# A change to a kernel

A Trainium2 kernel in raw Bass for eight cores. Each change is traced through the code before it is run; then its result is given, and at the end why.

## The inputs

From the reference program:

~~~python
kernel_name = 'mk_prb_d1_jaxref_4096_d99dc6'
def setup_inputs(seed: int = 0):
    np.random.seed(seed)
    _w = jnp.asarray
    def _L0_attn_setup():
        import jax, jax.numpy as jnp
        import numpy as np
        import math
        NUM_HEADS = 32
        HEAD_DIM = 128
        HIDDEN = NUM_HEADS * HEAD_DIM
        BATCH = 2
        SEQ = 2048
        def _alibi_slopes(n_heads):
            closest_pow2 = 2 ** math.floor(math.log2(n_heads))
            base = 2.0 ** (-2.0 ** (-(math.log2(closest_pow2) - 3)))
            slopes = [base ** i for i in range(1, closest_pow2 + 1)]
            if closest_pow2 != n_heads:
                extra_base = 2.0 ** (-2.0 ** (-(math.log2(2 * closest_pow2) - 3)))
                n_extra = min(closest_pow2, n_heads - closest_pow2)
                slopes += [extra_base ** i for i in range(1, 2 * n_extra + 1, 2)]
            return jnp.asarray(slopes, dtype=jnp.float32)
        key = jax.random.key(seed)
        k1, k2, k3, k4 = jax.random.split(key, 4)
        hidden_states = jax.random.normal(k1, (BATCH, SEQ, HIDDEN), dtype=jnp.float32)
        Wq = jax.random.normal(k2, (HIDDEN, HIDDEN), dtype=jnp.float32) * 0.02
        Wkv = jax.random.normal(k3, (HIDDEN, 2 * HEAD_DIM), dtype=jnp.float32) * 0.02
        Wo = jax.random.normal(k4, (HIDDEN, HIDDEN), dtype=jnp.float32) * 0.02
        return {'hidden_states': hidden_states, 'Wq': Wq, 'Wkv': Wkv, 'Wo': Wo}
    _L0_attn_in = _L0_attn_setup()
    def _L0_ffn_setup():
        import jax, jax.numpy as jnp
        import numpy as np
        BLOCK = 32
        key = jax.random.key(seed)
        k1, k2, k3 = jax.random.split(key, 3)
        B, S, I, O = (2, 2048, 4096, 4096)
        A = jax.random.normal(k1, (B, S, I), dtype=jnp.float32)
        w_q = jax.random.randint(k2, (O, I), 0, 255, dtype=jnp.int32)
        scales = jax.random.uniform(k3, (O, I // BLOCK), dtype=jnp.float32) * 0.05
        return {'A': A, 'w_q': w_q, 'scales': scales}
    _L0_ffn_in = _L0_ffn_setup()
    _d = {
        "L0_attn_hidden_states": _L0_attn_in["hidden_states"],
        "L0_attn_Wq": _L0_attn_in["Wq"],
        "L0_attn_Wkv": _L0_attn_in["Wkv"],
        "L0_attn_Wo": _L0_attn_in["Wo"],
        "L0_ffn_w_q": _L0_ffn_in["w_q"],
        "L0_ffn_scales": _L0_ffn_in["scales"],
    }
    _x0 = _d["L0_attn_hidden_states"]
    _d["L0_attn_hidden_states"] = jax.random.normal(jax.random.fold_in(jax.random.key(seed), 1), (4, 2048, 4096), dtype=_x0.dtype)
    del _x0
    return _d
~~~

## The kernel

This version passes the check below. Parts that the changes do not touch are left out, as marked.

~~~python
import math
from contextlib import ExitStack
import numpy as np
import concourse.bass as bass
import concourse.mybir as mybir
from concourse.bass_utils import run_bass_kernel_spmd
F32 = mybir.dt.float32
BF16 = mybir.dt.bfloat16
I32 = mybir.dt.int32
AF = mybir.ActivationFunctionType
ALU = mybir.AluOpType
B, S, D = 4, 2048, 4096
NH, HD = 32, 128
NT = 16
ATT_SCALE = 1.0 / math.sqrt(HD)
RING = 5
UPFRONT = 4
ESLOTS = 8
LAG = 2
SPAN_MAX = 54.0
UNDERFLOW = 104.0
def _alibi_slopes(n_heads):
    cp2 = 2 ** math.floor(math.log2(n_heads))
    base = 2.0 ** (-2.0 ** (-(math.log2(cp2) - 3)))
    slopes = [base ** i for i in range(1, cp2 + 1)]
    if cp2 != n_heads:
        eb = 2.0 ** (-2.0 ** (-(math.log2(2 * cp2) - 3)))
        ne = min(cp2, n_heads - cp2)
        slopes += [eb ** i for i in range(1, 2 * ne + 1, 2)]
    return np.asarray(slopes, dtype=np.float64)
SLOPES = _alibi_slopes(NH)
def chrono_q(half, j):
    return 2 * j + half
def chrono_k(half, kb):
    return 2 * kb + half if kb < 8 else (2 * (kb - 8) - 1 + half) % NT
def perm_chrono_blocks(half):
    return [chrono_k(half, kb) for kb in range(NT)]
# ... lines 38 to 49 left out
    units, tiles, segs = [], [], []
    n_mask = 0
# ... lines 52 to 92 left out
UNITS, TILES, SEGS = attention_plan()
NTILES = len(TILES)
NSEG = len(SEGS)
def build_bias(half):
    out = np.zeros((128, NSEG), dtype=np.float64)
    p = np.arange(128, dtype=np.float64)
    for n, (h, r, kb, a, b) in enumerate(SEGS):
        w = q_tile_blocks(h)
        j0 = 4 * r + a // w * w
        shift = chrono_q(half, j0) * 128 + (2 * (w - 1) + 1) * 64 - 0.5
        ck = chrono_k(half, kb)
        if ck > chrono_q(half, 4 * r + b - 1):
            out[:, n] = -30000.0
        else:
            out[:, n] = SLOPES[h] * (ck * 128 + p - shift)
    return out.astype(np.float32)
def build_masks():
    return np.triu(np.ones((128, 128), dtype=np.float32))
SEMS = ("xld00", "xld01", "xld10", "xld11", "xld20", "xld21", "bias", "masks", "ident", "wkv", "panel2", "ring0", "ring1", "ring2", "ring3", "ring4",
        "xt0", "xt1", "sc0", "sc1", "sc2", "out0", "out1",
        "ones", "eps", "bn", "std", "rcp", "xn", "xtr", "xev", "kvmm", "kvev", "vtr", "vtev",
        "q0mm", "q0ev", "qmm", "qev", "smm", "exp", "mask", "av", "rec", "norm", "deq", "fmm", "omm", "oev")
def build_nc():
    nc = bass.Bass("TRN2", target_bir_lowering=False)
    x_d = nc.dram_tensor("x", [S, D], F32, kind="ExternalInput").ap()
    xt_d = nc.dram_tensor("xt", [D, 1024], F32, kind="ExternalInput").ap()
    wq_d = nc.dram_tensor("wq", [NH, 128, D], F32, kind="ExternalInput").ap()
    wkv_d = nc.dram_tensor("wkv", [128, 2 * D], F32, kind="ExternalInput").ap()
    wo_d = nc.dram_tensor("wo", [32, 128, D], F32, kind="ExternalInput").ap()
    wqi_d = nc.dram_tensor("wqi", [32, 128, D], I32, kind="ExternalInput").ap()
    scales_d = nc.dram_tensor("scales", [32, 128, 128], F32, kind="ExternalInput").ap()
    ident_d = nc.dram_tensor("ident", [128, 128], F32, kind="ExternalInput").ap()
    masks_d = nc.dram_tensor("masks", [128, 128], F32, kind="ExternalInput").ap()
    bias_d = nc.dram_tensor("bias", [128, NSEG], F32, kind="ExternalInput").ap()
    out_d = nc.dram_tensor("out", [D, 1024], F32, kind="ExternalOutput").ap()
    with ExitStack() as stk:
        en = stk.enter_context
        sem = {k: en(nc.semaphore(k)) for k in SEMS}
        xnt = en(nc.sbuf_tensor("xnt", [128, 32 * 1024], BF16))
        kt = en(nc.sbuf_tensor("kt", [128, NT * 128], BF16))
        vt = en(nc.sbuf_tensor("vt", [128, NT * 128], BF16))
        ident = en(nc.sbuf_tensor("ident_s", [128, 128], BF16))
        ones = en(nc.sbuf_tensor("ones_s", [128, 128], BF16))
        masks = en(nc.sbuf_tensor("masks_s", [128, 128], BF16))
        bias = en(nc.sbuf_tensor("bias_s", [128, NSEG], F32))
        scl = en(nc.sbuf_tensor("scl", [128, 3 * 128], F32))
        ring = [en(nc.sbuf_tensor(f"ring{i}_s", [128, D], BF16)) for i in range(2)]
        st1 = ExitStack()
        en1 = st1.enter_context
        en1(nc.sbuf_tensor("qat_first", [128, UPFRONT * 1024], BF16))
        xn_tm = en1(nc.sbuf_tensor("xn_tm", [128, 2 * 2048], BF16))
        xnt_o = en1(nc.sbuf_tensor("xnt_o", [128, 2 * 32 * 256], BF16))
        wkv = en1(nc.sbuf_tensor("wkv_s", [128, 2 * D], BF16))
        xblk = en1(nc.sbuf_tensor("xblk", [128, 3 * D], F32))
        vtmp = en1(nc.sbuf_tensor("vtmp", [128, 256], BF16))
        lnst = en1(nc.sbuf_tensor("lnst", [128, 2 * 48], F32))
        lnag = en1(nc.sbuf_tensor("lnag", [128, 4], F32))
        lnsd = en1(nc.sbuf_tensor("lnsd", [128, 4], F32))
        eps = en1(nc.sbuf_tensor("eps_s", [128, 1], F32))
        psA_tr = en1(nc.psum_tensor("psA_tr", [128, 2048], BF16))
        psA_k = en1(nc.psum_tensor("psA_k", [128, 512], F32))
        psA_v = en1(nc.psum_tensor("psA_v", [128, 512], F32))
        psA_vt = en1(nc.psum_tensor("psA_vt", [128, 1024], BF16))
        st1.close()
        qat = en(nc.sbuf_tensor("qat", [128, NH * 1024], BF16))
        ring += [en(nc.sbuf_tensor(f"ring{i}_s", [128, D], BF16)) for i in range(2, RING)]
        st2 = ExitStack()
        en2 = st2.enter_context
        expb = en2(nc.sbuf_tensor("expb", [128, ESLOTS * 512], BF16))
        recb = en2(nc.sbuf_tensor("recb", [128, 512], F32))
        ps_sc = en2(nc.psum_tensor("ps_sc", [128, 1024], F32))
        ps_av = en2(nc.psum_tensor("ps_av", [128, 1024], F32))
        ps_sum = en2(nc.psum_tensor("ps_sum", [128, 1024], F32))
        ps_q = en2(nc.psum_tensor("ps_q", [128, 1024], F32))
        st2.close()
        xt = en(nc.sbuf_tensor("xt_s", [128, 2 * 1024], F32))
        outst = en(nc.sbuf_tensor("outst", [128, 2 * 1024], F32))
        ps_o = en(nc.psum_tensor("ps_o", [128, 4 * 1024], F32))
        def panel_source(n):
            if n < 32:
                return wq_d[n]
            return (wqi_d if n % 2 == 0 else wo_d)[(n - 32) // 2]
        def ring_slot(n):
            return n if n < 2 else (n - 3) % RING
        def ring_landed(n):
            if n == 2:
                return sem["panel2"], 16
            k = ring_slot(n)
            return sem[f"ring{k}"], 16 if n < 2 else ((n - 3) // RING + 1 + (k < 2)) * 16
        def panel(n):
            return xnt_o[:, 8192:8192 + D] if n == 2 else ring[ring_slot(n)][:]
        stage_jobs = {
# ... lines 185 to 217 left out
        q0_jobs = [j for j in all_jobs if j[0] == "q"]
        kv_order = [j[1] for j in all_jobs if j[0] == "kv"]
        assert kv_order == [j[1] for j in all_jobs if j[0] == "vt"]
        def q0_count(h):
            return max(n for n, j in enumerate(q0_jobs) if j[1] == h) + 1
        def sync_program(e):
            for t in range(NT):
                for f in range(2):
                    if t >= 3:
                        e.wait_ge(sem["xn"], 2 * (t - 3) + f + 1)
                    e.dma_start(out=xblk[:, t % 3 * D + f * 2048:t % 3 * D + (f + 1) * 2048],
                                in_=x_d[t * 128:(t + 1) * 128, f * 2048:(f + 1) * 2048]).then_inc(
                                    sem[f"xld{t % 3}{f}"], 16)
            e.dma_start(out=bias[:], in_=bias_d).then_inc(sem["bias"], 16)
            for ob in range(3):
                e.dma_start(out=scl[:, ob * 128:(ob + 1) * 128], in_=scales_d[ob]).then_inc(sem[f"sc{ob}"], 16)
            e.wait_ge(sem["norm"], 64)
            e.wait_ge(sem["av"], NTILES)
            for ob in range(2):
                e.dma_start(out=xt[:, ob * 1024:(ob + 1) * 1024],
                            in_=xt_d[ob * 128:(ob + 1) * 128, :]).then_inc(sem[f"xt{ob}"], 16)
            for ob in range(32):
                e.wait_ge(sem["oev"], 2 * ob + 2)
                b = ob % 2
                e.dma_start(out=out_d[ob * 128:(ob + 1) * 128, :],
                            in_=outst[:, b * 1024:(b + 1) * 1024]).then_inc(sem[f"out{b}"], 16)
                if ob + 3 < 32:
                    e.wait_ge(sem["deq"], ob + 1)
                    e.dma_start(out=scl[:, ob % 3 * 128:(ob % 3 + 1) * 128],
                                in_=scales_d[ob + 3]).then_inc(sem[f"sc{ob % 3}"], 16)
                if ob + 2 < 32:
                    e.dma_start(out=xt[:, b * 1024:(b + 1) * 1024],
                                in_=xt_d[(ob + 2) * 128:(ob + 3) * 128, :]).then_inc(sem[f"xt{b}"], 16)
            for b in range(2):
                e.wait_ge(sem[f"out{b}"], 16 * 16)
        def gpsimd_program(e):
            e.memset(eps[:], 1e-5).then_inc(sem["eps"], 1)
            e.memset(ones[:], 1.0).then_inc(sem["ones"], 1)
            e.dma_start(out=ident[:], in_=ident_d).then_inc(sem["ident"], 16)
            e.wait_ge(sem["xld11"], 16)
            e.dma_start(out=panel(0), in_=panel_source(0)).then_inc(sem["ring0"], 16)
            e.wait_ge(sem["xld01"], 2 * 16)
            e.dma_start(out=panel(1), in_=panel_source(1)).then_inc(sem["ring1"], 16)
            e.wait_ge(sem["xld21"], 2 * 16)
            e.dma_start(out=panel(2), in_=panel_source(2)).then_inc(sem["panel2"], 16)
            e.wait_ge(sem["q0mm"], q0_count(0))
            e.dma_start(out=panel(3), in_=panel_source(3)).then_inc(ring_landed(3)[0], 16)
            e.wait_ge(sem["xld21"], 3 * 16)
            e.dma_start(out=wkv[:], in_=wkv_d).then_inc(sem["wkv"], 16)
            e.dma_start(out=masks[:], in_=masks_d).then_inc(sem["masks"], 16)
            e.wait_ge(sem["xld01"], 5 * 16)
            for n in range(4, 96):
                if n == 4:
                    e.wait_ge(sem["q0mm"], q0_count(1))
                elif n == 5:
                    e.wait_ge(sem["xn"], 32)
                elif n >= 8:
                    m = n - RING
                    if m < UPFRONT:
                        e.wait_ge(sem["q0mm"], q0_count(m))
                    elif m < 32:
                        e.wait_ge(sem["qmm"], 2 * (m - UPFRONT + 1))
                    elif m % 2 == 0:
                        e.wait_ge(sem["fmm"], (m - 32) // 2 + 1)
                    else:
                        e.wait_ge(sem["omm"], 2 * ((m - 32) // 2 + 1))
                e.dma_start(out=panel(n), in_=panel_source(n)).then_inc(ring_landed(n)[0], 16)
        def vector_program(e):
            def statistics(t, c0, c1):
                b3, b2 = t % 3, t % 2
                if c0 == 0:
                    if t >= 2:
                        e.wait_ge(sem["rcp"], t - 1)
                for c in range(c0, c1):
                    if c % 4 == 0:
                        e.wait_ge(sem[f"xld{b3}{c // 4}"], (t // 3 + 1) * 16)
                    ins = e.bn_stats(lnst[:, b2 * 48 + c * 6:b2 * 48 + (c + 1) * 6],
                                     xblk[:, b3 * D + c * 512:b3 * D + (c + 1) * 512])
                if c1 == 8:
                    ins.then_inc(sem["bn"], 1)
                    e.wait_ge(sem["bn"], 2 * t + 1)
                    if t >= 2:
                        e.wait_ge(sem["xn"], 2 * (t - 1))
                    e.bn_aggr(lnag[:, 2 * b2:2 * b2 + 2], lnst[:, b2 * 48:(b2 + 1) * 48]).then_inc(sem["bn"], 1)
# ... lines 302 to 304 left out
            def apply(t):
                e.wait_ge(sem["rcp"], t + 1)
                for f in range(2):
                    hb = 2 * t + f
                    if hb >= 2:
                        e.wait_ge(sem["xtr"], 2 * (hb - 1))
                    e.tensor_scalar(xn_tm[:, f * 2048:(f + 1) * 2048],
                                    xblk[:, t % 3 * D + f * 2048:t % 3 * D + (f + 1) * 2048],
                                    lnag[:, t % 2 * 2:t % 2 * 2 + 1], lnsd[:, 2 + t % 2:3 + t % 2],
                                    ALU.subtract, ALU.mult).then_inc(sem["xn"], 1)
# ... lines 315 to 326 left out
            def reciprocal_part(u, k):
                b = u % 2
                if k == 0:
                    e.wait_ge(sem["av"], UNITS[u]["last"] + 1)
                    if u >= 1:
                        e.wait_ge(sem["norm"], u)
                e.reciprocal(recb[:, k * 128:(k + 1) * 128],
                             ps_sum[:, b * 512 + k * 128:b * 512 + (k + 1) * 128]).then_inc(sem["rec"], 1)
            def normalize(u):
                b, c0 = u % 2, UNITS[u]["h"] * 1024 + UNITS[u]["r"] * 512
                e.wait_ge(sem["rec"], 4 * (u + 1))
                e.tensor_tensor(qat[:, c0:c0 + 512], ps_av[:, b * 512:(b + 1) * 512], recb[:],
                                ALU.mult).then_inc(sem["norm"], 1)
            def mask_tile(t):
                e.wait_ge(sem["exp"], t["T"] + 1)
                c0 = t["T"] % ESLOTS * 512 + t["diag"] * 128
                e.tensor_tensor(expb[:, c0:c0 + 128], expb[:, c0:c0 + 128], masks[:],
                                ALU.mult).then_inc(sem["mask"], 1)
            def dequant(ob):
                n = 32 + 2 * ob
                e.wait_ge(*ring_landed(n))
                e.wait_ge(sem[f"sc{ob % 3}"], (ob // 3 + 1) * 16)
                w = panel(n).rearrange("p (t c) -> p t c", c=128)
                s = bass.AP(scl, ob % 3 * 128, [[3 * 128, 128], [0, 32], [1, 128]])
                e.scalar_tensor_tensor(w, w, 128.0, s, ALU.subtract, ALU.mult).then_inc(sem["deq"], 1)
            e.wait_ge(sem["masks"], 16)
            for unit in UNITS:
                u = unit["u"]
                masked = [t for t in TILES[unit["first"]:unit["last"] + 1] if t["diag"] is not None]
                done = 0 if u >= 1 else 5
                for t in masked:
                    while done < min(t["T"] - unit["first"] - LAG, 5):
                        if done < 4:
                            reciprocal_part(u - 1, done)
                        else:
                            normalize(u - 1)
                        done += 1
                    mask_tile(t)
                while done < 5:
                    if done < 4:
                        reciprocal_part(u - 1, done)
                    else:
                        normalize(u - 1)
                    done += 1
                if u in (61, 63):
                    dequant((u - 61) // 2)
            for k in range(4):
                reciprocal_part(63, k)
            normalize(63)
            for ob in range(32):
                b = ob % 2
                e.wait_ge(sem[f"xt{b}"], (ob // 2 + 1) * 16)
                if ob >= 2:
                    e.wait_ge(sem[f"out{b}"], (ob // 2) * 16)
                for c in range(2):
                    e.wait_ge(sem["omm"], 2 * ob + c + 1)
                    p0 = (ob % 4) * 1024 + c * 512
                    e.tensor_tensor(outst[:, b * 1024 + c * 512:b * 1024 + (c + 1) * 512], ps_o[:, p0:p0 + 512],
                                    xt[:, b * 1024 + c * 512:b * 1024 + (c + 1) * 512],
                                    ALU.add).then_inc(sem["oev"], 1)
                if ob + 2 < 32:
                    dequant(ob + 2)
        def scalar_program(e):
            def kv_evac(pair):
                i = kv_order.index(pair)
                e.wait_ge(sem["kvmm"], i + 1)
                e.copy(kt[:, pair * 256:(pair + 1) * 256], psA_k[:, 0:256])
                if i >= 1:
                    e.wait_ge(sem["vtr"], i)
                e.copy(vtmp[:], psA_v[:, 0:256]).then_inc(sem["kvev"], 1)
            def v_evac(pair):
                e.wait_ge(sem["vtr"], kv_order.index(pair) + 1)
                e.copy(vt[:, pair * 256:(pair + 1) * 256], psA_vt[:, 0:256]).then_inc(sem["vtev"], 1)
            def root(t):
                e.wait_ge(sem["bn"], 2 * t + 2)
# ... lines 402 to 407 left out
                e.wait_ge(sem["q0mm"], n + 1)
                e.mul(qat[:, h * 1024 + pair * 256:h * 1024 + (pair + pairs) * 256],
                      ps_q[:, n % 2 * 512:n % 2 * 512 + pairs * 256], ATT_SCALE).then_inc(sem["q0ev"], 1)
            def stage_evacs(t, g):
                for job, _, after in stage_share(t, g):
                    if after == job_matmuls(job):
                        if job[0] == "kv":
                            kv_evac(job[1])
                        elif job[0] == "vt":
                            v_evac(job[1])
                        else:
                            q0_evac(job)
# ... lines 420 to 424 left out
                    e.wait_ge(sem["q0mm"], q0_count(2))
# ... lines 426 to 441 left out
            def q_evac(n):
                e.wait_ge(sem["qmm"], n + 1)
                h, c = UPFRONT + n // 2, n % 2
                e.mul(qat[:, h * 1024 + c * 512:h * 1024 + (c + 1) * 512], ps_q[:, c * 512:(c + 1) * 512],
                      ATT_SCALE).then_inc(sem["qev"], 1)
            e.wait_ge(sem["bias"], 16)
            for t in TILES:
                T = t["T"]
                e.wait_ge(sem["smm"], T + 1)
                if T >= ESLOTS:
                    e.wait_ge(sem["av"], T + 1 - ESLOTS)
                for a, b, col in t["segs"]:
                    ins = e.activation(expb[:, T % ESLOTS * 512 + a * 128:T % ESLOTS * 512 + b * 128],
                                       ps_sc[:, T % 2 * 512 + a * 128:T % 2 * 512 + b * 128], AF.Exp,
                                       bias=bias[:, col:col + 1])
                ins.then_inc(sem["exp"], 1)
                for n in q_done_after(T):
                    q_evac(n)
        first_tile = [min(t["T"] for t in TILES if t["h"] == h) for h in range(NH)]
        spare = [sum(0.259 + 0.107 * (b - a) for a, b, _ in t["segs"]) * 1.8 - 0.162 * (t["hi"] - t["lo"])
                 for t in TILES]
        q_done = [0]
        for t in TILES:
            T, h = t["T"], t["h"]
            even = 64 * (NH - UPFRONT) * sum(max(v, 0) for v in spare[:T + 1]) / sum(max(v, 0) for v in spare)
            due = 64 * (NH - UPFRONT)
            if h + 1 < NH:
                part = (T + 1 - first_tile[h]) / (first_tile[h + 1] - first_tile[h])
                due = 64 * max(h + 1 - UPFRONT + part, 0)
            q_done.append(int(min(max(even, due), 64 * (NH - UPFRONT))))
        def q_share(T):
            return range(q_done[T], q_done[T + 1])
        def q_done_after(T):
            return [m // 32 for m in q_share(T) if m % 32 == 31]
        def tensor_program(e):
            def x_transpose(t, g):
                gid = t * 4 + g
                e.wait_ge(sem["xn"], 2 * t + g // 2 + 1)
                if gid >= 2:
                    e.wait_ge(sem["xev"], gid - 1)
                for i in range(8):
                    c0 = (g * 8 + i) * 128
                    ins = e.transpose(psA_tr[:, g % 2 * 1024 + i * 128:g % 2 * 1024 + (i + 1) * 128],
                                      xn_tm[:, c0:c0 + 128], ident[:])
                ins.then_inc(sem["xtr"], 1)
            def kv_project(pair, a, b):
                if a == 0:
# ... lines 489 to 510 left out
                        e.wait_ge(sem["q0ev"], n - 1)
# ... lines 512 to 516 left out
                    ins.then_inc(sem["q0mm"], 1)
            def stage_matmuls(t, g):
                for job, a, b in stage_share(t, g):
                    if job[0] == "kv":
                        kv_project(job[1], a, b)
                    elif job[0] == "vt":
                        v_transpose(job[1])
                    else:
                        q0_project(job, a, b)
            def v_transpose(pair):
# ... lines 527 to 530 left out
                for i in range(2):
                    ins = e.transpose(psA_vt[:, i * 128:(i + 1) * 128], vtmp[:, i * 128:(i + 1) * 128], ident[:])
                ins.then_inc(sem["vtr"], 1)
            e.wait_ge(sem["ident"], 16)
            for t in range(NT):
# ... lines 536 to 540 left out
            def q_matmuls(share):
                for m in share:
                    n, dt = m // 32, m % 32
                    h, c = UPFRONT + n // 2, n % 2
                    if dt == 0:
                        if c == 0:
                            e.wait_ge(*ring_landed(h))
                        if n >= 2:
                            e.wait_ge(sem["qev"], n - 1)
                        else:
                            e.wait_ge(sem["q0ev"], len(q0_jobs))
                    ins = e.matmul(ps_q[:, c * 512:(c + 1) * 512], panel(h)[:, dt * 128:(dt + 1) * 128],
                                   xnt[:, dt * 1024 + c * 512:dt * 1024 + (c + 1) * 512],
                                   start=(dt == 0), stop=(dt == 31))
                    if dt == 31:
                        ins.then_inc(sem["qmm"], 1)
            def scores(t):
                T, h, r = t["T"], t["h"], t["r"]
                if T == UNITS[t["u"]]["first"]:
                    if h < UPFRONT:
                        e.wait_ge(sem["q0ev"], len(q0_jobs))
                    else:
                        e.wait_ge(sem["qev"], 2 * (h - UPFRONT) + r + 1)
                if T >= 2:
                    e.wait_ge(sem["exp"], T - 1)
                q0 = h * 1024 + r * 512
                e.matmul(ps_sc[:, T % 2 * 512 + t["lo"] * 128:T % 2 * 512 + t["hi"] * 128],
                         kt[:, t["kb"] * 128:(t["kb"] + 1) * 128],
                         qat[:, q0 + t["lo"] * 128:q0 + t["hi"] * 128],
                         start=True, stop=True).then_inc(sem["smm"], 1)
            def weighted_sum(t):
                T, u = t["T"], t["u"]
                b = u % 2
                first, last = T == UNITS[u]["first"], T == UNITS[u]["last"]
                e.wait_ge(sem["exp"], T + 1)
                if t["diag"] is not None:
                    e.wait_ge(sem["mask"], t["n_mask"])
                if first and u >= 2:
                    e.wait_ge(sem["norm"], u - 1)
                for ps, lhsT in ((ps_av, vt[:, t["kb"] * 128:(t["kb"] + 1) * 128]), (ps_sum, ones[:])):
                    for i, (lo, hi) in enumerate(t["runs"]):
                        ins = e.matmul(ps[:, b * 512 + lo * 128:b * 512 + hi * 128], lhsT,
                                       expb[:, T % ESLOTS * 512 + lo * 128:T % ESLOTS * 512 + hi * 128],
                                       start=(first and i == 0), stop=(last and i == len(t["runs"]) - 1))
                ins.then_inc(sem["av"], 1)
            e.wait_ge(sem["vtev"], 8)
            e.wait_ge(sem["ones"], 1)
            for T in range(NTILES + LAG):
                if T < NTILES:
                    scores(TILES[T])
                    q_matmuls(q_share(T))
                if T >= LAG:
                    weighted_sum(TILES[T - LAG])
            for ob in range(32):
                nf, no = 32 + 2 * ob, 33 + 2 * ob
                p0 = (ob % 4) * 1024
                e.wait_ge(sem["deq"], ob + 1)
                if ob == 0:
                    e.wait_ge(sem["exp"], NTILES)
                elif ob < 4:
                    e.wait_ge(sem["qev"], 2 * (NH - UPFRONT))
                    e.wait_ge(sem["norm"], 64)
                else:
                    e.wait_ge(sem["oev"], 2 * (ob - 3))
                for dt in range(32):
                    for c in range(2):
                        ins = e.matmul(ps_o[:, p0 + c * 512:p0 + (c + 1) * 512],
                                       panel(nf)[:, dt * 128:(dt + 1) * 128],
                                       xnt[:, dt * 1024 + c * 512:dt * 1024 + (c + 1) * 512],
                                       start=(dt == 0), stop=False)
                ins.then_inc(sem["fmm"], 1)
                e.wait_ge(*ring_landed(no))
                e.wait_ge(sem["norm"], 64)
                for h in range(NH):
                    for c in range(2):
                        ins = e.matmul(ps_o[:, p0 + c * 512:p0 + (c + 1) * 512],
                                       panel(no)[:, h * 128:(h + 1) * 128],
                                       qat[:, h * 1024 + c * 512:h * 1024 + (c + 1) * 512],
                                       start=False, stop=(h == NH - 1))
                        if h == NH - 1:
                            ins.then_inc(sem["omm"], 1)
        with nc.Block() as block:
            block.sync(sync_program)
# ... lines 624 to 672 left out
~~~

## The check

Each version is built for the chip and then run in the instruction-level simulator with its race detector on. The run must end, and the outputs must be finite and agree with the reference within bounds. A version can fail by a data race, a semaphore race, a deadlock, NaN or inf, wrong values, a read of memory that it has not written, or a refusal by the build. The simulator fills memory that was never written with NaN and refuses most reads of bytes that still belong to an earlier tile. The race detector takes semaphore waits and drains, with what follows from them, as order. Queue order serves between TensorE's matmuls and transposes, except in the row-tile case below; on another engine it does not order a compute instruction's write after an earlier compute instruction's read, whatever the distance. It also counts as data races, when nothing orders them, two engines on one PSUM bank and 32-partition quadrant, reads included; two matmuls from different row tiles of one tiling mode into one bank and quadrant; and two Pool instructions in which different Q7 cores both read or both write the same 16 partitions, the cores being counted from each operand's start partition. A wait on an engine's compute instruction covers its earlier compute instructions. Most reads of SBUF or PSUM bytes last written under another tensor's name are refused, padding included.

## Change 1, to the kernel above

~~~diff
--- before.py
+++ after.py
@@ -16,9 +16,10 @@
 RING = 5
 UPFRONT = 4
 ESLOTS = 8
-LAG = 2
+LAG = 3
 SPAN_MAX = 54.0
 UNDERFLOW = 104.0
+VECTOR_SUMS = (32, 63)
 def _alibi_slopes(n_heads):
     cp2 = 2 ** math.floor(math.log2(n_heads))
     base = 2.0 ** (-2.0 ** (-(math.log2(cp2) - 3)))
@@ -93,6 +94,55 @@
 UNITS, TILES, SEGS = attention_plan()
 NTILES = len(TILES)
 NSEG = len(SEGS)
+def summed_by_vector(u):
+    return VECTOR_SUMS[0] <= u < VECTOR_SUMS[1]
+def fill_plan():
+    n_panels = NH - UPFRONT + 32
+    need, own = [], []
+    for t in TILES:
+        unit = UNITS[t["u"]]
+        blocks, length = t["hi"] - t["lo"], unit["last"] + 1 - unit["first"]
+        scalar = sum(0.26 + 0.107 * (b - a) for a, b, _ in t["segs"])
+        vector = (0.22 if t["diag"] is not None else 0.0) + 4.4 / length
+        if summed_by_vector(t["u"]):
+            vector += 0.06 + 0.135 * blocks + 1.8 / length
+        need.append(max(scalar, vector))
+        own.append((2 if summed_by_vector(t["u"]) else 3) * 0.054 * blocks)
+    lo, hi = 0.0, 10.0
+    for _ in range(60):
+        k = (lo + hi) / 2
+        if sum(max(k * n - o, 0.0) for n, o in zip(need, own)) < n_panels * 64 * 0.218:
+            lo = k
+        else:
+            hi = k
+    even = [0.0]
+    for n, o in zip(need, own):
+        even.append(even[-1] + max(hi * n - o, 0.0))
+    even = [v * n_panels * 64 / even[-1] for v in even]
+    first_tile = [min(t["T"] for t in TILES if t["h"] == h) for h in range(NH)]
+    def end(i):
+        return next(T for T in range(NTILES) if even[T + 1] >= min(64 * (i + 1), n_panels * 64) - 0.5)
+    order, n_q, n_f = [], 0, 0
+    for i in range(n_panels):
+        q_left = NH - UPFRONT - n_q
+        due = any(end(min(i + 1 + k, n_panels - 1)) > first_tile[UPFRONT + n_q + k] - 3 for k in range(q_left))
+        if n_f == 32 or (q_left and due):
+            order.append(("q", UPFRONT + n_q))
+            n_q += 1
+        else:
+            order.append(("f", n_f))
+            n_f += 1
+    bounds = [(0, 0)] + [(first_tile[h] - 2, 64 * (order.index(("q", h)) + 1)) for h in range(UPFRONT, NH)]
+    done = []
+    for T in range(NTILES + 1):
+        v = even[T]
+        for (t0, v0), (t1, v1) in zip(bounds, bounds[1:]):
+            if t0 <= T and v0 <= v1:
+                v = max(v, min(v0 + (v1 - v0) * (T - t0) / (t1 - t0), v1))
+        done.append(max(int(v), done[-1] if done else 0))
+    done[-1] = n_panels * 64
+    return order, done
+FILL, FILL_DONE = fill_plan()
 def build_bias(half):
     out = np.zeros((128, NSEG), dtype=np.float64)
     p = np.arange(128, dtype=np.float64)
@@ -109,9 +159,10 @@
 def build_masks():
     return np.triu(np.ones((128, 128), dtype=np.float32))
 SEMS = ("xld00", "xld01", "xld10", "xld11", "xld20", "xld21", "bias", "masks", "ident", "wkv", "panel2", "ring0", "ring1", "ring2", "ring3", "ring4",
-        "xt0", "xt1", "sc0", "sc1", "sc2", "out0", "out1",
+        "xt0", "xt1", "xr0", "xr1", "fst0", "fst1", "sc0", "sc1", "sc2", "out0", "out1",
         "ones", "eps", "bn", "std", "rcp", "xn", "xtr", "xev", "kvmm", "kvev", "vtr", "vtev",
-        "q0mm", "q0ev", "qmm", "qev", "smm", "exp", "mask", "av", "rec", "norm", "deq", "fmm", "omm", "oev")
+        "q0mm", "q0ev", "fill", "qev", "fev", "smm", "exp", "mask", "acc", "merge", "high", "low", "usum", "av", "rec", "norm", "deq", "omm",
+        "oev")
 def build_nc():
     nc = bass.Bass("TRN2", target_bir_lowering=False)
     x_d = nc.dram_tensor("x", [S, D], F32, kind="ExternalInput").ap()
@@ -124,6 +175,7 @@
     ident_d = nc.dram_tensor("ident", [128, 128], F32, kind="ExternalInput").ap()
     masks_d = nc.dram_tensor("masks", [128, 128], F32, kind="ExternalInput").ap()
     bias_d = nc.dram_tensor("bias", [128, NSEG], F32, kind="ExternalInput").ap()
+    part_d = nc.dram_tensor("part", [D, 1024], F32, kind="Internal").ap()
     out_d = nc.dram_tensor("out", [D, 1024], F32, kind="ExternalOutput").ap()
     with ExitStack() as stk:
         en = stk.enter_context
@@ -160,6 +212,10 @@
         en2 = st2.enter_context
         expb = en2(nc.sbuf_tensor("expb", [128, ESLOTS * 512], BF16))
         recb = en2(nc.sbuf_tensor("recb", [128, 512], F32))
+        acc = en2(nc.sbuf_tensor("acc", [128, 2 * 512], F32))
+        acc_hl = en2(nc.sbuf_tensor("acc_hl", [128, 2 * 512], BF16))
+        xtf = en2(nc.sbuf_tensor("xtf", [128, 2 * 512], F32))
+        fst = en2(nc.sbuf_tensor("fst", [128, 2 * 512], F32))
         ps_sc = en2(nc.psum_tensor("ps_sc", [128, 1024], F32))
         ps_av = en2(nc.psum_tensor("ps_av", [128, 1024], F32))
         ps_sum = en2(nc.psum_tensor("ps_sum", [128, 1024], F32))
@@ -168,10 +224,10 @@
         xt = en(nc.sbuf_tensor("xt_s", [128, 2 * 1024], F32))
         outst = en(nc.sbuf_tensor("outst", [128, 2 * 1024], F32))
         ps_o = en(nc.psum_tensor("ps_o", [128, 4 * 1024], F32))
+        PANELS = [("q", h) for h in range(UPFRONT)] + FILL + [("o", ob) for ob in range(32)]
         def panel_source(n):
-            if n < 32:
-                return wq_d[n]
-            return (wqi_d if n % 2 == 0 else wo_d)[(n - 32) // 2]
+            kind, i = PANELS[n]
+            return {"q": wq_d, "f": wqi_d, "o": wo_d}[kind][i]
         def ring_slot(n):
             return n if n < 2 else (n - 3) % RING
         def ring_landed(n):
@@ -220,6 +276,20 @@
         assert kv_order == [j[1] for j in all_jobs if j[0] == "vt"]
         def q0_count(h):
             return max(n for n, j in enumerate(q0_jobs) if j[1] == h) + 1
+        def fill_share(T):
+            return range(FILL_DONE[T], FILL_DONE[T + 1]) if T < NTILES else range(0)
+        def chunks_done(T):
+            return [m // 32 for m in fill_share(T) if m % 32 == 31]
+        def chunks_before(kind, n):
+            return sum(FILL[k // 2][0] == kind for k in range(n))
+        def chunk_tile(n):
+            return next(T for T in range(NTILES) if FILL_DONE[T + 1] > 32 * n)
+        quarter_tile = {(ob, part): chunk_tile(2 * FILL.index(("f", ob))) - 8 + part
+                        for ob in range(32) for part in range(4)}
+        def dequant_parts(T):
+            return [k for k in sorted(quarter_tile) if quarter_tile[k] == T]
+        n_added = {t["T"]: k for k, t in enumerate(t for t in TILES if summed_by_vector(t["u"]))}
+        n_summed = {u: u - VECTOR_SUMS[0] for u in range(*VECTOR_SUMS)}
         def sync_program(e):
             for t in range(NT):
                 for f in range(2):
@@ -231,23 +301,38 @@
             e.dma_start(out=bias[:], in_=bias_d).then_inc(sem["bias"], 16)
             for ob in range(3):
                 e.dma_start(out=scl[:, ob * 128:(ob + 1) * 128], in_=scales_d[ob]).then_inc(sem[f"sc{ob}"], 16)
+            e.wait_ge(sem["xn"], 32)
+            for n in range(2):
+                e.dma_start(out=xtf[:, n * 512:(n + 1) * 512],
+                            in_=xt_d[0:128, n * 512:(n + 1) * 512]).then_inc(sem[f"xt{n}"], 16)
+            for n in range(64):
+                ob, c = n // 2, n % 2
+                e.wait_ge(sem["fev"], n + 1)
+                e.dma_start(out=part_d[ob * 128:(ob + 1) * 128, c * 512:(c + 1) * 512],
+                            in_=fst[:, c * 512:(c + 1) * 512]).then_inc(sem[f"fst{c}"], 16)
+                if ob + 1 < 32:
+                    e.dma_start(out=xtf[:, c * 512:(c + 1) * 512],
+                                in_=xt_d[(ob + 1) * 128:(ob + 2) * 128, c * 512:(c + 1) * 512]).then_inc(
+                                    sem[f"xt{c}"], 16)
+                if c == 1 and ob + 3 < 32:
+                    e.wait_ge(sem["deq"], 4 * (ob + 1))
+                    e.dma_start(out=scl[:, ob % 3 * 128:(ob % 3 + 1) * 128],
+                                in_=scales_d[ob + 3]).then_inc(sem[f"sc{ob % 3}"], 16)
+            for c in range(2):
+                e.wait_ge(sem[f"fst{c}"], 32 * 16)
             e.wait_ge(sem["norm"], 64)
             e.wait_ge(sem["av"], NTILES)
             for ob in range(2):
                 e.dma_start(out=xt[:, ob * 1024:(ob + 1) * 1024],
-                            in_=xt_d[ob * 128:(ob + 1) * 128, :]).then_inc(sem[f"xt{ob}"], 16)
+                            in_=part_d[ob * 128:(ob + 1) * 128, :]).then_inc(sem[f"xr{ob}"], 16)
             for ob in range(32):
                 e.wait_ge(sem["oev"], 2 * ob + 2)
                 b = ob % 2
                 e.dma_start(out=out_d[ob * 128:(ob + 1) * 128, :],
                             in_=outst[:, b * 1024:(b + 1) * 1024]).then_inc(sem[f"out{b}"], 16)
-                if ob + 3 < 32:
-                    e.wait_ge(sem["deq"], ob + 1)
-                    e.dma_start(out=scl[:, ob % 3 * 128:(ob % 3 + 1) * 128],
-                                in_=scales_d[ob + 3]).then_inc(sem[f"sc{ob % 3}"], 16)
                 if ob + 2 < 32:
                     e.dma_start(out=xt[:, b * 1024:(b + 1) * 1024],
-                                in_=xt_d[(ob + 2) * 128:(ob + 3) * 128, :]).then_inc(sem[f"xt{b}"], 16)
+                                in_=part_d[(ob + 2) * 128:(ob + 3) * 128, :]).then_inc(sem[f"xr{b}"], 16)
             for b in range(2):
                 e.wait_ge(sem[f"out{b}"], 16 * 16)
         def gpsimd_program(e):
@@ -275,12 +360,10 @@
                     m = n - RING
                     if m < UPFRONT:
                         e.wait_ge(sem["q0mm"], q0_count(m))
-                    elif m < 32:
-                        e.wait_ge(sem["qmm"], 2 * (m - UPFRONT + 1))
-                    elif m % 2 == 0:
-                        e.wait_ge(sem["fmm"], (m - 32) // 2 + 1)
+                    elif m < UPFRONT + len(FILL):
+                        e.wait_ge(sem["fill"], 2 * (m - UPFRONT + 1))
                     else:
-                        e.wait_ge(sem["omm"], 2 * ((m - 32) // 2 + 1))
+                        e.wait_ge(sem["omm"], 2 * (m - UPFRONT - len(FILL) + 1))
                 e.dma_start(out=panel(n), in_=panel_source(n)).then_inc(ring_landed(n)[0], 16)
         def vector_program(e):
             def statistics(t, c0, c1):
@@ -324,10 +407,38 @@
                 apply(t)
                 if t + 1 < NT:
                     statistics(t + 1, 4, 8)
+            def accumulate(t):
+                k, i = n_added[t["T"]], t["T"] - UNITS[t["u"]]["first"]
+                a0, s0, lo, hi = i % 2 * 512, t["T"] % ESLOTS * 512, t["lo"] * 128, t["hi"] * 128
+                e.wait_ge(sem["exp"], t["T"] + 1)
+                if t["diag"] is not None:
+                    e.wait_ge(sem["mask"], t["n_mask"])
+                if i < 2:
+                    if k >= 2:
+                        e.wait_ge(sem["merge"], n_summed[t["u"]])
+                        e.wait_ge(sem["low"], n_summed[t["u"]])
+                    e.tensor_copy(acc[:, a0:a0 + 512], expb[:, s0:s0 + 512]).then_inc(sem["acc"], 1)
+                else:
+                    e.wait_ge(sem["acc"], k - 1)
+                    e.tensor_tensor(acc[:, a0 + lo:a0 + hi], acc[:, a0 + lo:a0 + hi], expb[:, s0 + lo:s0 + hi],
+                                    ALU.add).then_inc(sem["acc"], 1)
+            def merge(u):
+                e.wait_ge(sem["acc"], n_added[UNITS[u]["last"]] + 1)
+                e.tensor_tensor(acc[:, 0:512], acc[:, 0:512], acc[:, 512:1024], ALU.add).then_inc(sem["merge"], 1)
+            def split(u):
+                e.wait_ge(sem["merge"], n_summed[u] + 1)
+                if n_summed[u] >= 1:
+                    e.wait_ge(sem["usum"], n_summed[u])
+                e.tensor_copy(acc_hl[:, 0:512], acc[:, 0:512]).then_inc(sem["high"], 1)
+                e.wait_ge(sem["high"], n_summed[u] + 1)
+                e.tensor_tensor(acc_hl[:, 512:1024], acc[:, 0:512], acc_hl[:, 0:512],
+                                ALU.subtract).then_inc(sem["low"], 1)
             def reciprocal_part(u, k):
                 b = u % 2
                 if k == 0:
                     e.wait_ge(sem["av"], UNITS[u]["last"] + 1)
+                    if summed_by_vector(u):
+                        e.wait_ge(sem["usum"], n_summed[u] + 1)
                     if u >= 1:
                         e.wait_ge(sem["norm"], u)
                 e.reciprocal(recb[:, k * 128:(k + 1) * 128],
@@ -342,40 +453,57 @@
                 c0 = t["T"] % ESLOTS * 512 + t["diag"] * 128
                 e.tensor_tensor(expb[:, c0:c0 + 128], expb[:, c0:c0 + 128], masks[:],
                                 ALU.mult).then_inc(sem["mask"], 1)
-            def dequant(ob):
-                n = 32 + 2 * ob
-                e.wait_ge(*ring_landed(n))
-                e.wait_ge(sem[f"sc{ob % 3}"], (ob // 3 + 1) * 16)
-                w = panel(n).rearrange("p (t c) -> p t c", c=128)
-                s = bass.AP(scl, ob % 3 * 128, [[3 * 128, 128], [0, 32], [1, 128]])
+            def dequant(ob, part):
+                n = PANELS.index(("f", ob))
+                if part == 0:
+                    e.wait_ge(*ring_landed(n))
+                    e.wait_ge(sem[f"sc{ob % 3}"], (ob // 3 + 1) * 16)
+                w = panel(n).rearrange("p (t c) -> p t c", c=128)[:, part * 8:(part + 1) * 8, :]
+                s = bass.AP(scl, ob % 3 * 128, [[3 * 128, 128], [0, 8], [1, 128]])
                 e.scalar_tensor_tensor(w, w, 128.0, s, ALU.subtract, ALU.mult).then_inc(sem["deq"], 1)
+            def fill_evac(n):
+                k, b = chunks_before("f", n), n % 2
+                e.wait_ge(sem["fill"], n + 1)
+                e.wait_ge(sem[f"xt{b}"], (k // 2 + 1) * 16)
+                if k >= 2:
+                    e.wait_ge(sem[f"fst{b}"], (k // 2) * 16)
+                e.tensor_tensor(fst[:, b * 512:(b + 1) * 512], ps_q[:, b * 512:(b + 1) * 512],
+                                xtf[:, b * 512:(b + 1) * 512], ALU.add).then_inc(sem["fev"], 1)
+            def finish_units(T):
+                for u in range(64):
+                    after = T - UNITS[u]["last"]
+                    if summed_by_vector(u):
+                        if after == 2:
+                            merge(u)
+                            split(u)
+                        elif after in (6, 7):
+                            reciprocal_part(u, 2 * (after - 6))
+                            reciprocal_part(u, 2 * (after - 6) + 1)
+                        elif after == 8:
+                            normalize(u)
+                    elif LAG < after <= LAG + 4:
+                        reciprocal_part(u, after - LAG - 1)
+                    elif after == LAG + 5:
+                        normalize(u)
+            for T in range(-8, 0):
+                for ob, part in dequant_parts(T):
+                    dequant(ob, part)
             e.wait_ge(sem["masks"], 16)
-            for unit in UNITS:
-                u = unit["u"]
-                masked = [t for t in TILES[unit["first"]:unit["last"] + 1] if t["diag"] is not None]
-                done = 0 if u >= 1 else 5
-                for t in masked:
-                    while done < min(t["T"] - unit["first"] - LAG, 5):
-                        if done < 4:
-                            reciprocal_part(u - 1, done)
-                        else:
-                            normalize(u - 1)
-                        done += 1
-                    mask_tile(t)
-                while done < 5:
-                    if done < 4:
-                        reciprocal_part(u - 1, done)
-                    else:
-                        normalize(u - 1)
-                    done += 1
-                if u in (61, 63):
-                    dequant((u - 61) // 2)
-            for k in range(4):
-                reciprocal_part(63, k)
-            normalize(63)
+            for T in range(NTILES + LAG + 6):
+                if T < NTILES and TILES[T]["diag"] is not None:
+                    mask_tile(TILES[T])
+                finish_units(T)
+                if 1 <= T <= NTILES and summed_by_vector(TILES[T - 1]["u"]):
+                    accumulate(TILES[T - 1])
+                if T >= 1:
+                    for n in chunks_done(T - 1):
+                        if FILL[n // 2][0] == "f":
+                            fill_evac(n)
+                for ob, part in dequant_parts(T):
+                    dequant(ob, part)
             for ob in range(32):
                 b = ob % 2
-                e.wait_ge(sem[f"xt{b}"], (ob // 2 + 1) * 16)
+                e.wait_ge(sem[f"xr{b}"], (ob // 2 + 1) * 16)
                 if ob >= 2:
                     e.wait_ge(sem[f"out{b}"], (ob // 2) * 16)
                 for c in range(2):
@@ -384,8 +512,6 @@
                     e.tensor_tensor(outst[:, b * 1024 + c * 512:b * 1024 + (c + 1) * 512], ps_o[:, p0:p0 + 512],
                                     xt[:, b * 1024 + c * 512:b * 1024 + (c + 1) * 512],
                                     ALU.add).then_inc(sem["oev"], 1)
-                if ob + 2 < 32:
-                    dequant(ob + 2)
         def scalar_program(e):
             def kv_evac(pair):
                 i = kv_order.index(pair)
@@ -440,8 +566,8 @@
             for g in range(8):
                 stage_evacs(NT + g // 4, g % 4)
             def q_evac(n):
-                e.wait_ge(sem["qmm"], n + 1)
-                h, c = UPFRONT + n // 2, n % 2
+                h, c = FILL[n // 2][1], n % 2
+                e.wait_ge(sem["fill"], n + 1)
                 e.mul(qat[:, h * 1024 + c * 512:h * 1024 + (c + 1) * 512], ps_q[:, c * 512:(c + 1) * 512],
                       ATT_SCALE).then_inc(sem["qev"], 1)
             e.wait_ge(sem["bias"], 16)
@@ -450,29 +576,16 @@
                 e.wait_ge(sem["smm"], T + 1)
                 if T >= ESLOTS:
                     e.wait_ge(sem["av"], T + 1 - ESLOTS)
+                    if summed_by_vector(TILES[T - ESLOTS]["u"]):
+                        e.wait_ge(sem["acc"], n_added[T - ESLOTS] + 1)
                 for a, b, col in t["segs"]:
                     ins = e.activation(expb[:, T % ESLOTS * 512 + a * 128:T % ESLOTS * 512 + b * 128],
                                        ps_sc[:, T % 2 * 512 + a * 128:T % 2 * 512 + b * 128], AF.Exp,
                                        bias=bias[:, col:col + 1])
                 ins.then_inc(sem["exp"], 1)
-                for n in q_done_after(T):
-                    q_evac(n)
-        first_tile = [min(t["T"] for t in TILES if t["h"] == h) for h in range(NH)]
-        spare = [sum(0.259 + 0.107 * (b - a) for a, b, _ in t["segs"]) * 1.8 - 0.162 * (t["hi"] - t["lo"])
-                 for t in TILES]
-        q_done = [0]
-        for t in TILES:
-            T, h = t["T"], t["h"]
-            even = 64 * (NH - UPFRONT) * sum(max(v, 0) for v in spare[:T + 1]) / sum(max(v, 0) for v in spare)
-            due = 64 * (NH - UPFRONT)
-            if h + 1 < NH:
-                part = (T + 1 - first_tile[h]) / (first_tile[h + 1] - first_tile[h])
-                due = 64 * max(h + 1 - UPFRONT + part, 0)
-            q_done.append(int(min(max(even, due), 64 * (NH - UPFRONT))))
-        def q_share(T):
-            return range(q_done[T], q_done[T + 1])
-        def q_done_after(T):
-            return [m // 32 for m in q_share(T) if m % 32 == 31]
+                for n in chunks_done(T):
+                    if FILL[n // 2][0] == "q":
+                        q_evac(n)
         def tensor_program(e):
             def x_transpose(t, g):
                 gid = t * 4 + g
@@ -538,22 +651,27 @@
                     stage_matmuls(t, g)
             for g in range(8):
                 stage_matmuls(NT + g // 4, g % 4)
-            def q_matmuls(share):
+            def fill_matmuls(share):
                 for m in share:
                     n, dt = m // 32, m % 32
-                    h, c = UPFRONT + n // 2, n % 2
+                    k, c = UPFRONT + n // 2, n % 2
+                    kind, i = FILL[n // 2]
                     if dt == 0:
-                        if c == 0:
-                            e.wait_ge(*ring_landed(h))
-                        if n >= 2:
-                            e.wait_ge(sem["qev"], n - 1)
+                        if c == 0 and kind == "q":
+                            e.wait_ge(*ring_landed(k))
+                        elif c == 0:
+                            e.wait_ge(sem["deq"], 4 * (i + 1))
+                        if n < 2:
+                            e.wait_ge(sem["q0ev"], len(q0_jobs))
+                        elif FILL[n // 2 - 1][0] == "q":
+                            e.wait_ge(sem["qev"], chunks_before("q", n - 1))
                         else:
-                            e.wait_ge(sem["q0ev"], len(q0_jobs))
-                    ins = e.matmul(ps_q[:, c * 512:(c + 1) * 512], panel(h)[:, dt * 128:(dt + 1) * 128],
+                            e.wait_ge(sem["fev"], chunks_before("f", n - 1))
+                    ins = e.matmul(ps_q[:, c * 512:(c + 1) * 512], panel(k)[:, dt * 128:(dt + 1) * 128],
                                    xnt[:, dt * 1024 + c * 512:dt * 1024 + (c + 1) * 512],
                                    start=(dt == 0), stop=(dt == 31))
                     if dt == 31:
-                        ins.then_inc(sem["qmm"], 1)
+                        ins.then_inc(sem["fill"], 1)
             def scores(t):
                 T, h, r = t["T"], t["h"], t["r"]
                 if T == UNITS[t["u"]]["first"]:
@@ -577,46 +695,54 @@
                     e.wait_ge(sem["mask"], t["n_mask"])
                 if first and u >= 2:
                     e.wait_ge(sem["norm"], u - 1)
-                for ps, lhsT in ((ps_av, vt[:, t["kb"] * 128:(t["kb"] + 1) * 128]), (ps_sum, ones[:])):
+                passes = [(ps_av, vt[:, t["kb"] * 128:(t["kb"] + 1) * 128])]
+                if not summed_by_vector(u):
+                    passes.append((ps_sum, ones[:]))
+                for ps, lhsT in passes:
                     for i, (lo, hi) in enumerate(t["runs"]):
                         ins = e.matmul(ps[:, b * 512 + lo * 128:b * 512 + hi * 128], lhsT,
                                        expb[:, T % ESLOTS * 512 + lo * 128:T % ESLOTS * 512 + hi * 128],
                                        start=(first and i == 0), stop=(last and i == len(t["runs"]) - 1))
                 ins.then_inc(sem["av"], 1)
+            def unit_sum(u):
+                b = u % 2
+                e.wait_ge(sem["low"], n_summed[u] + 1)
+                e.wait_ge(sem["norm"], u - 1)
+                for i in range(2):
+                    ins = e.matmul(ps_sum[:, b * 512:(b + 1) * 512], ones[:], acc_hl[:, i * 512:(i + 1) * 512],
+                                   start=(i == 0), stop=(i == 1))
+                ins.then_inc(sem["usum"], 1)
             e.wait_ge(sem["vtev"], 8)
             e.wait_ge(sem["ones"], 1)
             for T in range(NTILES + LAG):
                 if T < NTILES:
                     scores(TILES[T])
-                    q_matmuls(q_share(T))
+                    fill_matmuls(fill_share(T))
                 if T >= LAG:
                     weighted_sum(TILES[T - LAG])
+                for unit in UNITS:
+                    if summed_by_vector(unit["u"]) and T == unit["last"] + 5:
+                        unit_sum(unit["u"])
             for ob in range(32):
-                nf, no = 32 + 2 * ob, 33 + 2 * ob
-                p0 = (ob % 4) * 1024
-                e.wait_ge(sem["deq"], ob + 1)
+                n, p0 = UPFRONT + len(FILL) + ob, (ob % 4) * 1024
+                e.wait_ge(*ring_landed(n))
                 if ob == 0:
                     e.wait_ge(sem["exp"], NTILES)
+                    e.wait_ge(sem["norm"], 62)
                 elif ob < 4:
                     e.wait_ge(sem["qev"], 2 * (NH - UPFRONT))
+                    e.wait_ge(sem["fev"], 64)
                     e.wait_ge(sem["norm"], 64)
                 else:
                     e.wait_ge(sem["oev"], 2 * (ob - 3))
-                for dt in range(32):
+                for h in range(NH):
+                    if h == NH - 1:
+                        e.wait_ge(sem["norm"], 64)
                     for c in range(2):
                         ins = e.matmul(ps_o[:, p0 + c * 512:p0 + (c + 1) * 512],
-                                       panel(nf)[:, dt * 128:(dt + 1) * 128],
-                                       xnt[:, dt * 1024 + c * 512:dt * 1024 + (c + 1) * 512],
-                                       start=(dt == 0), stop=False)
-                ins.then_inc(sem["fmm"], 1)
-                e.wait_ge(*ring_landed(no))
-                e.wait_ge(sem["norm"], 64)
-                for h in range(NH):
-                    for c in range(2):
-                        ins = e.matmul(ps_o[:, p0 + c * 512:p0 + (c + 1) * 512],
-                                       panel(no)[:, h * 128:(h + 1) * 128],
+                                       panel(n)[:, h * 128:(h + 1) * 128],
                                        qat[:, h * 1024 + c * 512:h * 1024 + (c + 1) * 512],
-                                       start=False, stop=(h == NH - 1))
+                                       start=(h == 0), stop=(h == NH - 1))
                         if h == NH - 1:
                             ins.then_inc(sem["omm"], 1)
         with nc.Block() as block:
~~~

### Trace

1. Hunks in order.
 - Constants: LAG 2→3; VECTOR_SUMS = (32, 63).
 - `fill_plan`: FILL (28 q and 32 f panels, 64 matmuls each) and FILL_DONE per tile.
 - Semaphores: xr, fst, fill, fev, acc, merge, high, low, usum arrive; qmm and fmm leave.
 - Memory: DRAM `part_d`; SBUF `acc`, `acc_hl`, `xtf`, `fst` in stage 2.
 - PANELS order and index helpers.
 - Sync: xtf loads, fst stores, scl reloads, part reads.
 - GpSimd: ring waits on fill and omm.
 - Vector: accumulate, merge, split, quartered dequant, fill_evac, a per-tile schedule.
 - Scalar: extra acc wait, q_evac from FILL.
 - Tensor: fill_matmuls, unit_sum, an output loop with only the Wo part.

2. Space, in bytes per partition. Permanent before stage 1: xnt 65536, kt and vt 8192, three small 768, scl 1536, two rings 16384 = 92416 plus bias. Stage 2 adds qat 65536, three rings 24576, expb 8192, recb 2048, acc 4096, acc_hl 2048, xtf 4096, fst 4096 = 114688. Stage 1 adds 8192+8192+32768+16384+49152 = 114688, then vtmp, lnst and small ones. Stage 2 is no larger than the passing stage 1, so it fits.

3. Aliasing. Counted from the stage base, xblk is 65536–114688. Rings take 65536–90112, expb to 98304, recb to 100352, acc to 104448, acc_hl to 106496, xtf to 110592, fst to 114688. All new tensors lie over xblk. xtf loads follow `e.wait_ge(sem["xn"], 32)`, the last apply. The first acc write waits for exp, which follows smm and so all stage-1 transposes and applies. fst waits for fill. Later, xt (90112–98304) covers expb and outst (98304–106496) covers recb, acc, acc_hl. xt waits for norm 64 and av NTILES; outst waits for xr, itself issued after those. No live bytes are overwritten.

4. ps_q handover. Chunk n uses bank n%2. For n=2 the wait is on the kind of FILL[0]: `chunks_before(..., n - 1)` counts chunks 0..0, so includes n−2. In a mid-stream chunk n=40 it counts 0..38, including 38. Panels have two chunks, so n−2 has kind FILL[n//2−1]. Each evacuator waits `fill >= n+1`. For n<2 all q0ev are awaited. Scalar and Vector evacuations of one bank are ordered through the matmul between them.

5. xtf, fst, part. f-chunk k uses slot k%2, equal to n%2. k=0: xt0≥16; k=2: xt0≥32 and fst0≥16. Sync reloads xtf after fev n+1, whose instruction read the old value; stores of one slot are separated by the fst wait. part reads follow `fst{c} >= 32*16`. The Trainium skill requires such a full-count wait between dependent DMAs. Each slot has its own semaphore, so no two in-flight increments mix.

6. Can Tensor wait for a q panel it has not yet computed? scores(T) precedes fill_share(T), so FILL_DONE[T] must cover the head. Bounds put 64*(index+1) at first_tile[h]−2; at T=t1 the interpolation gives exactly v1, and later T keep it by `min(..., v1)`. FILL keeps heads ascending, so qev 2*(h−4)+r+1 is chunk r of h. The matmuls finish two tiles before use. Not a cycle.

7. Dequant quarters lie at c−8..c−5 for a panel starting at tile c. `deq >= 4*(i+1)` is sound if consecutive f panels do not interleave: this needs starts at least 3 tiles apart, and an equal T is sorted by (ob, part). Densities: 3840 matmuls over roughly 600 to 700 tiles is about 6 each. NTILES comes partly from left-out lines, so this is an estimate. With the plan's need and own terms the densest tile is about 10, so 64 matmuls span over 6 tiles.
 Ring: dequant of panel idx waits for panel idx−5's fill, four panels or at least about 25 tiles earlier. scl: ob+3's load needs fev of ob; start(ob+3)−8 must follow end(ob)+1, and two whole panels (128 matmuls, at least about 12 tiles) lie between. Evacuation is issued before dequant within one T. No self-wait appears at these rates.

8. Unit finishing. Plain units: reciprocals at last+4..7, normalize at last+8. The next unit's part 0 waits for norm u; it is issued later if its length is at least 4 (at equality u ascends first). A unit has four diagonal key blocks, one for each query block, so at least 4 tiles. Summed unit: accumulate(last) at last+1, merge and split at last+2, unit_sum on Tensor at last+5, reciprocals at last+6. Tensor reaching last+5 needs masks to last+2 and exp last+3, whose acc wait is last−5: Vector has passed these. The final Vector T is NTILES+8; normalize(63) falls at NTILES+7.

9. acc buffers. i=0 and 1 copy into halves 0 and 1 after merge and low of the earlier unit (first unit k<2 has none). i=2 waits acc≥k−1, which covers k−2, the write to the same half. Merge awaits all; split awaits merge, high, and usum for acc_hl reuse. The Trainium skill says back-to-back Vector instructions do not make a read-after-write safe; these waits supply it. unit_sum writes ps_sum bank u%2 after `norm >= u-1`, so unit u−2 has been read. Slot reuse by exp waits both av and acc.

10. Does the copy for i<2 take stale columns? It copies all 512 columns, so the first two tiles must have lo=0, hi=4. For r=0, kb 0 and kb 8 are live for all four blocks (chrono half and half−1, where half 0 gets bias −30000 and exp 0); r=1 has more full tiles. From head 16 the slope is 2^(−17/4)≈0.053, and 1793*0.053≈94 is below 104, so nothing is dropped by underflow. Two full tiles therefore exist in each unit, but the order in which attention_plan emits them is left out. The printed lines neither show it nor contradict it; the suspicion stays open.

11. Numerics and legality. acc is fp32, bf16 high plus low keep about 16 bits, and ones sums them into fp32 PSUM. Mixed fp32/bf16 inputs all start at partition 0. Vector instructions take at most one PSUM input (ps_q with xtf). GpSimd touches no PSUM.

12. Output tail. ps_o spans all banks: ob 0 on ps_sc awaits exp NTILES; norm 62 covers heads 0..30, and h=31 awaits 64. ob 1–3 wait for norm 64, qev 56, fev 64, covering ps_av, ps_sum, ps_q. Rings: m=64 waits omm 2, m=90 omm 54. PANELS has 4+60+32=96 entries.

13. Weighing. Orders, counts and space close. What remains is the hidden tile order in step 10, which would give wrong sums, and the density estimate in step 7, which would give a hang or a data race. The riskiest new access is the whole-width acc copy; reuse is closed by the merge and low waits and slot life by `e.wait_ge(sem["acc"], n_added[T - ESLOTS] + 1)`. The forecast is a pass.

Verdict before the run: it passes the check (chance of passing: 79 in 100).

### Result

The version passed the check. It also gave the right result on a Trainium2 chip.

## Why change 1 passed

A near version failed with a data race:

~~~text
RaceCondition: Single-core race (core 0)
WRITE(xtf) without proper synchronization with prior op WRITE(xblk) that updates xld21 to 80, but this WRITE only waited on xld21 >= 64. Both are SDMA packets (numbered per (queue, engine) ring, over the whole run, in the order their producers registered them): prior is packets on HWDGE queue of SP (qSPDynamicHW) engines 0,1,2,3,4,5,6,7,8,9,10,11,12,13,14,15 (#29 on engine 0); current is packets on HWDGE queue of SP (qSPDynamicHW) engines 0,1,2,3,4,5,6,7,8,9,10,11,12,13,14,15 (#36 on engine 0): same ring (engine 0), but no packet from #29 up to (not including) #36 carries DMB or WB, and a bit  [cut]
[cut]
~~~

From that version to this one:

~~~diff
--- before.py
+++ after.py
@@ -285,5 +285,5 @@
         def chunk_tile(n):
             return next(T for T in range(NTILES) if FILL_DONE[T + 1] > 32 * n)
-        quarter_tile = {(ob, part): max(chunk_tile(2 * FILL.index(("f", ob))) - 8 + part, 0)
+        quarter_tile = {(ob, part): chunk_tile(2 * FILL.index(("f", ob))) - 8 + part
                         for ob in range(32) for part in range(4)}
         def dequant_parts(T):
@@ -302,4 +302,5 @@
             for ob in range(3):
                 e.dma_start(out=scl[:, ob * 128:(ob + 1) * 128], in_=scales_d[ob]).then_inc(sem[f"sc{ob}"], 16)
+            e.wait_ge(sem["xn"], 32)
             for n in range(2):
                 e.dma_start(out=xtf[:, n * 512:(n + 1) * 512],
@@ -473,7 +474,6 @@
                     after = T - UNITS[u]["last"]
                     if summed_by_vector(u):
-                        if after == 1:
+                        if after == 2:
                             merge(u)
-                        elif after == 2:
                             split(u)
                         elif after in (6, 7):
@@ -486,11 +486,14 @@
                     elif after == LAG + 5:
                         normalize(u)
+            for T in range(-8, 0):
+                for ob, part in dequant_parts(T):
+                    dequant(ob, part)
             e.wait_ge(sem["masks"], 16)
             for T in range(NTILES + LAG + 6):
                 if T < NTILES and TILES[T]["diag"] is not None:
                     mask_tile(TILES[T])
+                finish_units(T)
                 if 1 <= T <= NTILES and summed_by_vector(TILES[T - 1]["u"]):
                     accumulate(TILES[T - 1])
-                finish_units(T)
                 if T >= 1:
                     for n in chunks_done(T - 1):
~~~

The new staging tiles `xtf` and `fst` reuse bytes that held `xblk` in stage 1. The easiest place to break is the first `xtf` load, because sync issues it on the same queue as the `xblk` loads, soon after them. Issue order there does not finish the older DMA: the Trainium skill's DMA page says two DMAs through one engine are not ordered and that the completion semaphore is the order.

The near version lacked `e.wait_ge(sem["xn"], 32)` before the `xtf` loop. By then sync itself had waited only up to `xn` 26, for its last `xblk` load, so loads of tiles 13 to 15 could be in flight. The message names exactly this: WRITE(xtf) against the WRITE(xblk) that raises `xld21` to 80, the load of tile 14's second half, with only 64 waited on.

In this version `xn` 32 means that all sixteen applies are done. Each apply reads `xblk` after the statistics waited for both `xld` halves of its tile, so every load has landed and every reader has finished. That closes the write-after-write and the write-after-read at once. The near run stopped on this race, so the effect of the other differing lines was not run separately.

The trace in hindsight. The forecast was right. Step 3 decided it: it put `xtf` over `xblk` and quoted the `xn` wait as the closing line, although step 13 then ranked the whole-width `acc` copy as riskier. Step 2 said "Stage 2 is no larger than the passing stage 1". After the stage base, stage 2 with `qat` and the rings is 114688 bytes, and stage 1 is 114688 plus `vtmp` and the small tiles, so that holds. Step 10 rested on the left-out `attention_plan` and step 7 on an estimated tile density; the pass settles both for this plan: no stale column reached the sums beyond the bound, and no wait cycle arose.

To carry over. When new tiles are laid over a buffer filled by DMA, check that the first load into them waits for the old loads' completion and for their last compute readers; the same DMA queue gives neither.
